# Recurrent time mixing, a top-2 mixture of experts, and final layer normalisation

A Trainium2 kernel in raw Bass, and a series of changes to it. Each change is traced through the code, then its result is given.

Four batches of 1024 tokens pass through two time-mixing layers, a router, eight experts and a final normalisation, and each batch's phases are spread over the periods of other batches by tables such as `TENSOR_MIX` and `POOL_COMBINE`. Pool scatters token rows into `slot_rows` in HBM; the tensor engine turns them and multiplies them by the expert weights, split into high and low parts. The expert outputs gather in the one PSUM bank `ps_o`, `copy_out` on the vector engine moves them to `o_sb`, and SP stores them to `expert_rows`. Pool gathers each token's two expert rows into `picked`, and `gather_sum`, `final_rstd` and `final_norm` work on quarters of two tiles. Every engine runs its own program, and counting semaphores such as `o_made`, `o_copied` and `y_rstd_made` order them, with counts that grow over the batches.

## The inputs

The reference program's inputs, by name, type and shape:

~~~text
L0_attn_h: float32 [4, 1024, 128]
L0_attn_ln_w: float32 [2, 128]
L0_attn_ln_b: float32 [2, 128]
L0_attn_Wk: float32 [2, 128, 128]
L0_attn_Wv: float32 [2, 128, 128]
L0_attn_Wr: float32 [2, 128, 128]
L0_attn_Wo: float32 [2, 128, 128]
L0_ffn_router_w: float32 [128, 8]
L0_ffn_router_b: float32 [8]
L0_ffn_w_c_fc: float32 [8, 128, 512]
L0_ffn_b_c_fc: float32 [8, 1, 512]
L0_ffn_w_gate: float32 [8, 128, 512]
L0_ffn_b_gate: float32 [8, 1, 512]
L0_ffn_w_c_proj: float32 [8, 512, 128]
L0_ffn_b_c_proj: float32 [8, 1, 128]
~~~

## The kernel

This version passes the check below. Parts that the changes do not touch are left out, as marked.

~~~python
from contextlib import ExitStack
import numpy as np
import concourse.bass as bass
from concourse import mybir
ALU = mybir.AluOpType
ACT = mybir.ActivationFunctionType
AX = mybir.AxisListType
F32 = mybir.dt.float32
F32R = mybir.dt.float32r
BF16 = mybir.dt.bfloat16
U32 = mybir.dt.uint32
P = 128
B, T, L = 4, 1024, 2
TILES = T // P
HT = TILES // 2
HALF = HT * P
QUARTERS = 4
QT = TILES // QUARTERS
E, K, H = 8, 2, 512
HC = H // P
CAP = int(1.2 * K * T // E)
COLS = CAP + CAP % 2
PART = 104
PARTS = 3
SLOTS = PART * PARTS
GROUPS = -(-E * SLOTS // (4 * P))
ROWS = GROUPS * 4 * P
POINTS = E * HC
FAR = float(1 << 20)
EPS = 1e-5
DECAY = 0.95
assert CAP <= COLS <= SLOTS and L == 2 and K == 2
RING = 4
OUT_RING = 3
SLOT_RING = 3
TENSOR_HEAD = [("turn", 0, 0), ("kvr", 0, 0), ("turn", 0, 1), ("kvr", 0, 1), ("out", 0, 0), ("out", 0, 1),
# ... lines 37 to 40 left out
SCALAR_HEAD = [("turned", 0, 0), ("high", 0, 0), ("kr", 0, 0), ("turned", 0, 1), ("high", 1, 0), ("kr", 0, 1),
# ... lines 42 to 45 left out
VECTOR_HEAD = [("stats", 0, 0), ("stats", 0, 1), ("norm", 0, 0), ("norm", 0, 1), ("mix", 0, 0), ("mix", 0, 1),
# ... lines 47 to 53 left out
POOL_HEAD = [("rstd", 0, 0), ("rstd", 0, 1), ("low", 0, 0), ("low", 1, 0), ("rstd", 0, 2), ("rstd", 0, 3),
# ... lines 55 to 59 left out
FILL = {("weights", 0, 0): 12, ("turn", 0, 0): 5, ("kvr", 0, 0): 5, ("kvr", 0, 1): 1, ("turn", 0, 2): 11,
        ("kvr", 0, 2): 4, ("kvr", 0, 3): 1, ("turn", 0, 4): 3, ("turn", 0, 5): 6, ("turn", 1, 2): 9, ("kvr", 1, 2): 2,
        ("kvr", 1, 3): 2, ("slots", 0, 0): 10}
TENSOR_MIX = {9: [("turn", 0)], 10: [("kvr", 0)], 12: [("turn", 1)], 13: [("kvr", 1)], 14: [("out", 0)],
              17: [("out", 1)], 18: [("turn", 2)], 20: [("kvr", 2)], 21: [("turn", 3)], 22: [("kvr", 3)],
              24: [("out", 2)], 26: [("out", 3)]}
TENSOR_ROUTE = {2: [("turn", 4)], 3: [("turn", 5)], 4: [("logits", 0)], 5: [("logits", 1)], 8: [("count", 0)]}
SCALAR_MIX = {9: [("turned", 0)], 10: [("kr", 0)], 12: [("turned", 1)], 13: [("kr", 1)], 19: [("turned", 2)],
              20: [("kr", 2)], 21: [("turned", 3)], 23: [("kr", 3)]}
SCALAR_ROUTE = {2: [("turned", 4)], 4: [("turned", 5)], 6: [("lead", 0)]}
VECTOR_MIX = {6: [("norm", 0)], 9: [("norm", 1)], 11: [("mix", 0)], 14: [("mix", 1)], 15: [("add", 0), ("stats", 2)],
# ... lines 71 to 73 left out
VECTOR_AHEAD = {27: [("stats", 0)], 31: [("stats", 1)]}
VECTOR_ROUTE = {0: [("norm", 4)], 1: [("norm", 5)], 4: [("top", 0)], 5: [("top", 1), ("choice", 0)], 8: [("rows", 0)]}
VECTOR_COMBINE = {10: [("gather_sum", 1, 0)], 13: [("final_norm", 1, 0)], 29: [("gather_sum", 1, 1)],
                  31: [("final_norm", 1, 1)], 3: [("gather_sum", 2, 2)], 6: [("final_norm", 2, 2)],
                  7: [("gather_sum", 2, 3)], 9: [("final_norm", 2, 3)]}
VECTOR_COMBINE_LAST = {3: [("gather_sum", 2, 2)], 6: [("final_norm", 2, 2)], 7: [("gather_sum", 2, 3)],
# ... lines 80 to 82 left out
POOL_MIX = {15: [("rstd", 2)], 17: [("rstd", 3)], 26: [("rstd", 4)], 31: [("rstd", 5)]}
POOL_AHEAD = {28: [("rstd", 0)], 31: [("rstd", 1)]}
POOL_ROUTE = {6: [("shares", 0)]}
SCATTER_FROM = 9
GATHERS = {**{p: (2, 12 + p) for p in range(0, 4)}, **{p: (1, p - 4) for p in range(4, 9)},
           **{p: (1, p - 20) for p in range(25, 32)}}
GATHERS_LAST = {**{p: (2, 12 + p) for p in range(0, 4)}, **{p: (1, p - 4) for p in range(4, 20)}}
POOL_COMBINE = {10: [(1, 0)], 29: [(1, 1)], 3: [(2, 2)], 7: [(2, 3)]}
POOL_COMBINE_LAST = {3: [(2, 2)], 7: [(2, 3)], 10: [(1, 0)], 14: [(1, 1)], 18: [(1, 2)], 22: [(1, 3)]}
OUT_STORES = {0: [(2, 1), (2, 2)], 1: [(2, 3)], 2: [(1, 0)]}
OUT_STORES_LAST = {0: [(2, 1), (2, 2)], 1: [(2, 3)], 2: [(1, 0)], 3: [(1, 1)], 4: [(1, 2)], 5: [(1, 3)]}
PROJECTIONS = ({1: (0,), 2: (1,), 3: (2,)}, {2: (0,), 3: (1, 2)})
SLOT_TURNS = {6: (0, 3), 18: (0, 4), 28: (1, 0), 29: (1, 1), 30: (1, 2)}
def nth(b, per, k):
    return b * per + k
def step(b, n):
    return nth(b, 4, n + 1) if n < 4 else nth(b, 2, n - 3)
def mixed_by(b):
    return 4 * (max(b, 1) + 1)
def banks_between(b):
    return 2 if b < 2 else 1
def stored(b, i):
    return len([c for c in range(E * (b + 1)) if c % OUT_RING == i])
def later(b):
    return b > 0
def time_mix_moe(nc, h, ln_w, ln_b, Wk, Wv, Wr, Wo, router_w, router_b, w_fc, b_fc, w_gate, b_gate,
                 w_proj, b_proj, out):
    with ExitStack() as ctx:
        def sb(name, shape, dt=F32):
            return ctx.enter_context(nc.sbuf_tensor(name, shape, dt))
        def sem(name):
            return ctx.enter_context(nc.semaphore(name))
        ident = sb("ident", [P, P])
        upto = sb("upto", [P, P], BF16)
        ones = sb("ones", [P, P], BF16)
        decay = sb("decay", [P, HALF])
        power = sb("power", [P, TILES])
        expert_id = sb("expert_id", [P, TILES * K * E])
        expert_base = sb("expert_base", [P, TILES * K * E])
        lnw_sb = sb("lnw_sb", [P, L])
        lnb_sb = sb("lnb_sb", [P, L])
        w_mix = sb("w_mix", [P, 4 * L, P])
        router_sb = sb("router_sb", [P, E])
        rbias_sb = sb("rbias_sb", [P, E])
        fc_hi = sb("fc_hi", [P, E, H], F32R)
        fc_lo = sb("fc_lo", [P, E, H], F32R)
# ... lines 129 to 173 left out
        pair = [[ctx.enter_context(nc.psum_tensor(f"pair{i}{n}", [P, 512], F32)) for n in "gh"] for i in range(2)]
        ps_o = ctx.enter_context(nc.psum_tensor("ps_o", [P, 512], F32))
        bank = [ctx.enter_context(nc.psum_tensor(f"bank{i}", [P, 512], F32)) for i in range(3)]
        def mix_banks(b, n):
            if banks_between(b) == 2 and n % 2:
                return pair[0][0], pair[0][1], pair[1][0]
            return bank
        def out_bank(b, n):
            if b >= 2:
                return bank[1 + n % 2]
            return pair[1][1] if b == 0 and n % 2 else ps_o
        def route_banks(b):
            return (pair[1][1],) * 3 if b == 0 else bank
        def route_turned(b):
            return picked[:, HT:TILES, :, :].rearrange("p j k d -> p (j k d)") if b == 0 else normT
        slot_rows = nc.dram_tensor("slot_rows", [ROWS, P], F32, kind="Internal").ap()
        expert_rows = [nc.dram_tensor(f"expert_rows{i}", [E * SLOTS, P], F32, kind="Internal").ap()
# ... lines 191 to 244 left out
        g_made = sem("g_made")
        h_made = sem("h_made")
        g_copied = sem("g_copied")
        prod_made = sem("prod_made")
        hidden_made = sem("hidden_made")
        o_made = sem("o_made")
        o_copied = sem("o_copied")
        o_stored = [sem(f"o_stored{i}") for i in range(OUT_RING)]
        gathered = [sem(f"gathered{q}") for q in range(QUARTERS)]
        gathered_tile = [sem(f"gathered_tile{j}") for j in range(QT)]
        tile_step = sem("tile_step")
        part_made = sem("part_made")
        y_made = sem("y_made")
        y_stats_made = sem("y_stats_made")
        y_moments_made = sem("y_moments_made")
        y_shifted_made = sem("y_shifted_made")
        y_rstd_made = sem("y_rstd_made")
        y_normed = sem("y_normed")
        out_stored = [sem(f"out_stored{q}") for q in range(QUARTERS)]
        h_view = h.rearrange("b (j p) d -> b p j d", p=P)
# ... lines 265 to 269 left out
        def _(sp):
            def load_x(b):
                if b >= 2:
                    sp.wait_ge(normed_made[1], nth(b - 2, 2, 2))
                sp.dma_start(x_in[:, b % 2, :, :], h_view[b]).then_inc(x_loaded[b % 2], 16)
            def load_expert(e):
                if e >= 2:
                    sp.wait_ge(weights_split, e - 1)
                sp.dma_start(w_in[:, e % 2, 0:H], w_gate[e]).then_inc(expert_weights_in[e % 2], 16)
                sp.dma_start(w_in[:, e % 2, H:2 * H], w_fc[e]).then_inc(expert_weights_in[e % 2], 16)
            def load_slots(b, groups):
                for g in groups:
                    if g == 0:
                        sp.wait_ge(scattered, nth(b, 16 * TILES * K, 16 * TILES * K))
                        if later(b):
                            sp.wait_ge(slots_turned, nth(b - 1, GROUPS, GROUPS))
                        else:
                            sp.wait_ge(rows_zeroed, 16 * GROUPS)
                    elif g >= SLOT_RING:
                        sp.wait_ge(slots_turned, nth(b, GROUPS, g - SLOT_RING + 1))
                    sp.dma_start(slot_x[:, g % SLOT_RING, :, :], slot_view[g]).then_inc(slots_loaded[g], 16)
            def store_expert(b, e):
                if e == 0 and b >= 2:
                    for q in range(QUARTERS):
                        sp.wait_ge(gathered[q], nth(b - 2, 16 * K * QT, 16 * K * QT))
                sp.wait_ge(o_copied, nth(b, E, e + 1))
                i = (b * E + e) % OUT_RING
                sp.dma_start(expert_view[b % 2][e], o_sb[:, i, :, :]).then_inc(o_stored[i], 16)
            def store_out(b, q):
                sp.wait_ge(y_normed, nth(b, QUARTERS, q + 1))
                sp.dma_start(out_view[b][:, QT * q:QT * q + QT, :],
                             picked[:, QT * q:QT * q + QT, 0, :]).then_inc(out_stored[q], 16)
            def period(b):
                for e in range(E):
                    if e == 5 and b + 1 < B:
                        load_slots(b + 1, range(SLOT_RING))
                    store_expert(b, e)
                    if e == 1 and b + 3 < B:
                        load_x(b + 3)
                    for behind, q in (OUT_STORES if b + 1 < B else OUT_STORES_LAST).get(e, ()):
                        if b >= behind:
                            store_out(b - behind, q)
                    if e == 5 and b + 1 < B:
                        load_slots(b + 1, range(SLOT_RING, GROUPS))
# ... lines 314 to 330 left out
                load_expert(e)
            sp.dma_start(bproj_sb[:, :, :], b_proj.rearrange("e a d -> (e a d)").partition_broadcast(P))\
              .then_inc(bproj_in, 16)
            for e in range(E):
                sp.dma_start(proj_sb[:, e, :, :], w_proj[e].rearrange("(c p) d -> p c d", p=P)).then_inc(proj_in, 16)
            load_x(2)
            load_slots(0, range(GROUPS))
            for b in range(B):
                period(b)
            for q in range(QUARTERS - 1):
                store_out(B - 1, q)
            store_out(B - 1, QUARTERS - 1)
            for q in range(QUARTERS):
                sp.wait_ge(out_stored[q], nth(B, 16, 0))
        @block.tensor
        def _(pe):
            def fill(stage, b, n, ps):
                for _ in range(FILL.get((stage, b, n), 0)):
                    nc.tensor.matmul(ps[:, :].rearrange("p (j d) -> p j d", d=P), ones[:, :],
                                     ones[:, :].rearrange("p (o d) -> p o d", o=1).to_broadcast([P, 4, P]),
                                     start=True, stop=True)
            def turn(b, n):
# ... lines 353 to 372 left out
                for j in range(HT):
                    mm = nc.tensor.transpose(ps[:, P * j:P * j + P], source[:, HT * (n % 2) + j, :], ident[:, :])
                mm.then_inc(turned_ps[last], 1)
            def kvr(b, n):
                half = slice(HALF * (n % 2), HALF * (n % 2) + HALF)
# ... lines 378 to 404 left out
            def out(b, n):
# ... lines 406 to 415 left out
                for j in range(HT):
                    mm = nc.tensor.matmul(out_bank(b, n)[:, P * j:P * j + P],
                                          mixed[:, HALF * (n % 2) + P * j:HALF * (n % 2) + P * j + P],
                                          w_mix[:, 3 * L + n // 2, :], start=True, stop=True)
                mm.then_inc(out_made, 1)
            def logits(b, half):
                pe.wait_ge(router_in, 16 * 2)
# ... lines 423 to 430 left out
                for j in range(HT):
                    t = HT * half + j
                    mm = nc.tensor.matmul(route_banks(b)[2][:, E * t:E * t + E], route_turned(b)[:, P * t:P * t + P],
                                          router_sb[:, :], start=True, stop=True)
                mm.then_inc(logits_made, 1)
            def count(b, _):
                if later(b):
# ... lines 438 to 452 left out
                for j in range(TILES):
                    mm = nc.tensor.matmul(counts[:, :, 1, :], ones[:, :],
                                          chosen[:, j:j + 1, 0, :].to_broadcast([P, TILES, E]),
                                          start=False, stop=(j == TILES - 1), skip_group_check=True)
                mm.then_inc(counts_made, 1)
            stages = {"turn": turn, "kvr": kvr, "out": out, "logits": logits, "count": count}
            def turn_slots(b, g):
                mixed = min(step(b + 1, 3), 4 * B)
                if g == 0:
                    pe.wait_ge(r_copied, mixed)
                    pe.wait_ge(turned_sb[1], step(b, 5))
                if g == 1:
                    pe.wait_ge(k_copied, mixed)
                    pe.wait_ge(x_added, mixed - 1)
                    pe.wait_ge(rows_made, b + 1)
                if g == 2:
                    pe.wait_ge(kv_made, mixed)
                    pe.wait_ge(x_added, mixed)
                    pe.wait_ge(logits_copied, nth(b, 2, 2))
                if g < 2 and later(b):
                    pe.wait_ge(slots_copied, nth(b - 1, GROUPS, 4 + g))
                if g >= 3:
                    pe.wait_ge(slots_copied, nth(b, GROUPS, g - 2))
                if g == 3 and b + 1 < B:
                    pe.wait_ge(turned_sb[1], step(b + 1, 5))
                if g == 4 and b + 1 < B:
                    pe.wait_ge(rows_made, b + 2)
                if g == 4 and b + 2 < B:
                    pe.wait_ge(x_added, step(b + 2, 0))
                fill("slots", b, g, bank[g % 3])
                pe.wait_ge(slots_loaded[g], nth(b, 16, 16))
                for j in range(4):
                    mm = nc.tensor.transpose(bank[g % 3][:, P * j:P * j + P], slot_x[:, g % SLOT_RING, j, :],
                                             ident[:, :])
                mm.then_inc(slots_turned, 1)
            def hidden_pair(b, e, j):
                c = e * HC + j
                cols = slice(e * SLOTS, e * SLOTS + COLS)
                chunk = slice(P * j, P * j + P)
                if j == 0:
                    pe.wait_ge(slots_copied, nth(b, GROUPS, (e * SLOTS + COLS - 1) // (4 * P) + 1))
                    if not later(b):
                        pe.wait_ge(weights_split, e + 1)
# ... lines 496 to 501 left out
                for which, (hi, lo, made) in enumerate(((gate_hi, gate_lo, g_made), (fc_hi, fc_lo, h_made))):
                    ps = pair[c % 2][which][:, 0:COLS]
                    nc.tensor.matmul(ps, hi[:, e, chunk], slotT_hi[:, cols], start=True, stop=False)
                    nc.tensor.matmul(ps, hi[:, e, chunk], slotT_lo[:, cols], start=False, stop=False)
                    nc.tensor.matmul(ps, lo[:, e, chunk], slotT_hi[:, cols], start=False, stop=True).then_inc(made, 1)
            def project(b, e, part):
                if part == 0:
                    pe.wait_ge(hidden_made, nth(b, 2 * E, 2 * e + 2))
                    if e or later(b):
                        pe.wait_ge(o_copied, nth(b, E, e))
                if not later(b) and e == 0 and part == 0:
                    pe.wait_ge(proj_in, 16 * E)
                    pe.wait_ge(x_added, step(1, 3))
                for c in range(HC):
                    mm = nc.tensor.matmul(ps_o[0:PART, P * part:P * part + P],
                                          hidden[:, e % 2, c, PART * part:PART * part + PART], proj_sb[:, e, c, :],
                                          start=(c == 0), stop=(c == HC - 1))
                if part == PARTS - 1:
                    mm.then_inc(o_made, 1)
            def project_last():
                b, e = B - 1, E - 1
                pe.wait_ge(o_copied, nth(b, E, e))
                for c in range(HC):
                    if c % 2 == 0:
                        pe.wait_ge(hidden_made, nth(b, 2 * E, 2 * e + 1 + c // 2))
                    for part in range(PARTS):
                        mm = nc.tensor.matmul(ps_o[0:PART, P * part:P * part + P],
                                              hidden[:, e % 2, c, PART * part:PART * part + PART], proj_sb[:, e, c, :],
                                              start=(c == 0 and part == 0), stop=(c == HC - 1), skip_group_check=True)
                mm.then_inc(o_made, 1)
            def period(b):
                for point in range(POINTS):
                    e, j = divmod(point, HC)
                    hidden_pair(b, e, j)
                    if b + 1 < B:
                        for name, n in TENSOR_ROUTE.get(point, ()):
                            stages[name](b + 1, n)
                    if e > 0:
                        for part in PROJECTIONS[b + 2 < B].get(j, ()):
                            project(b, e - 1, part)
                    if point == 1 and b > 0:
                        for part in range(PARTS):
                            project(b - 1, E - 1, part)
                    if point in SLOT_TURNS:
                        ahead, g = SLOT_TURNS[point]
                        if b + ahead < B:
                            turn_slots(b + ahead, g)
                    if b + 2 < B:
                        for name, n in TENSOR_MIX.get(point, ()):
                            stages[name](b + 2, n)
# ... lines 552 to 554 left out
            for i in range(4 * L):
                mm = nc.tensor.transpose(pair[0][i // 4][:, P * (i % 4):P * (i % 4) + P], w_raw[:, i, :], ident[:, :])
            mm.then_inc(weights_turned, 1)
            for name, b, n in TENSOR_HEAD:
                stages[name](b, n)
            for g in range(3):
                turn_slots(0, g)
            for b in range(B):
                period(b)
            project_last()
        @block.scalar
        def _(act):
            def turned(b, n):
                half = n % 2
                last = n // 4
                act.wait_ge(turned_ps[last], step(b, n))
                if last and later(b):
                    act.wait_ge(r_made, mixed_by(b) - 1 + half)
                elif not last and step(b, n) > 2:
                    act.wait_ge(r_made, step(b, n) - 2)
                if n < 2 and b >= 2:
                    act.wait_ge(logits_made, nth(b - 1, 2, half + 1))
                if last and not later(b):
                    act.wait_ge(weights_turned, 1)
                tokens = slice(HALF * half, HALF * half + HALF)
                if not last:
                    nc.scalar.activation(normT[:, tokens], mix_banks(b, n)[0][:, :], ACT.Identity,
                                         bias=lnb_sb[:, n // 2:n // 2 + 1],
                                         scale=lnw_sb[:, n // 2:n // 2 + 1]).then_inc(turned_sb[0], 1)
                else:
                    nc.scalar.activation(route_turned(b)[:, tokens], route_banks(b)[0][:, :], ACT.Copy)\
                      .then_inc(turned_sb[1], 1)
# ... lines 587 to 601 left out
            def lead(b, _):
                act.wait_ge(gap_made, nth(b, 1, 1))
                if later(b):
                    act.wait_ge(share_made, nth(b - 1, 1, 1))
                nc.scalar.activation(gap_t[:, :], gap[:, :], ACT.Tanh, scale=0.5).then_inc(gap_turned, 1)
            stages = {"turned": turned, "kr": kr, "lead": lead}
            def copy_slots(b, g):
                act.wait_ge(slots_turned, nth(b, GROUPS, g + 1))
                if later(b):
                    act.wait_ge(h_made, nth(b - 1, POINTS, HC * min(E, (4 * P * (g + 1) - 1) // SLOTS + 1)))
                nc.scalar.activation(slotT_hi[:, 4 * P * g:4 * P * g + 4 * P], bank[g % 3][:, :], ACT.Copy)\
                  .then_inc(slots_high, 1)
            def high(e, _):
                act.wait_ge(expert_weights_in[e % 2], 32 * (e // 2 + 1))
                nc.scalar.activation(gate_hi[:, e, :], w_in[:, e % 2, 0:H], ACT.Copy)
                nc.scalar.activation(fc_hi[:, e, :], w_in[:, e % 2, H:2 * H], ACT.Copy).then_inc(weights_high, 1)
# ... lines 618 to 626 left out
            def silu(b, e, i):
                act.wait_ge(prod_made, nth(b, POINTS, e * HC + 2 * i + 2))
                if e >= 2 or later(b):
                    act.wait_ge(o_made, nth(b, E, e - 1))
                nc.scalar.activation(hidden[:, e % 2, 2 * i:2 * i + 2, 0:COLS], prod[:, e % 2, 2 * i:2 * i + 2, :],
                                     ACT.Silu).then_inc(hidden_made, 1)
            stages["high"] = high
            def period(b):
                for point in range(POINTS):
                    e, j = divmod(point, HC)
                    gate_copy(b, e, j)
                    if j == 0 and e > 0:
                        silu(b, e - 1, 1)
                    if point == 0 and b > 0:
                        silu(b - 1, E - 1, 1)
                    if j == 2:
                        silu(b, e, 0)
                    if b + 1 < B:
                        for name, n in SCALAR_ROUTE.get(point, ()):
                            stages[name](b + 1, n)
                    if point in SLOT_TURNS:
                        ahead, g = SLOT_TURNS[point]
                        if b + ahead < B:
                            copy_slots(b + ahead, g)
                    if b + 2 < B:
                        for name, n in SCALAR_MIX.get(point, ()):
                            stages[name](b + 2, n)
# ... lines 654 to 674 left out
        def _(dve):
            def source_of(b, n):
                return (x_in, x_mid, x_in)[n // 2][:, b % 2, :, :]
# ... lines 678 to 693 left out
            def norm_of(b, n):
# ... lines 695 to 699 left out
                if last and b >= RING:
                    dve.wait_ge(y_made, nth(b - RING, QUARTERS, QUARTERS))
                dve.wait_ge(moments_made[last], step(b, n))
                dst = x_ln[:, b % RING, :, :] if last else normed
# ... lines 704 to 712 left out
            def mix(b, n):
# ... lines 714 to 727 left out
                nc.vector.scalar_tensor_tensor(mixed[:, lo:hi], mixed[:, lo:hi], 1.0, kv_sb[:, lo:hi],
                                               ALU.add, ALU.mult).then_inc(mixed_made, 1)
            def add(b, n):
                layer, half = divmod(n, 2)
                tiles = slice(HT * half, HT * half + HT)
# ... lines 733 to 749 left out
            def top(b, half):
                tiles = range(HT * half, HT * half + HT)
                dve.wait_ge(router_in, 16 * 2)
                dve.wait_ge(logits_made, nth(b, 2, half + 1 if later(b) else 2))
                if later(b):
                    dve.wait_ge(top_index_made, nth(b - 1, 2, half + 1))
                nc.vector.tensor_tensor(logit[:, HT * half:HT * half + HT, :],
                                        route_banks(b)[2][:, HT * E * half:HT * E * half + HT * E]
                                        .rearrange("p (j e) -> p j e", e=E),
                                        rbias_sb[:, :].rearrange("p (o e) -> p o e", o=1).to_broadcast([P, HT, E]),
                                        ALU.add).then_inc(logits_copied, 1)
                dve.wait_ge(logits_copied, nth(b, 2, half + 1))
                if later(b):
# ... lines 763 to 792 left out
            def rows(b, _):
# ... lines 794 to 797 left out
                nc.vector.scalar_tensor_tensor(row_in[:, :], counts, float(CAP), expert_base[:, :],
                                               ALU.min, ALU.add).then_inc(rows_step, 1)
                nc.vector.tensor_scalar(row_far[:, :], counts, float(CAP), FAR, ALU.is_gt, ALU.mult)\
                  .then_inc(rows_step, 1)
                dve.wait_ge(rows_step, nth(b, 5, 2))
                nc.vector.tensor_tensor(row_both[:, 0, :, :], row_in[:, :].rearrange("p (c e) -> p c e", e=E),
                                        picks, ALU.mult).then_inc(rows_step, 1)
                nc.vector.tensor_tensor(row_far[:, :], row_far[:, :], row_in[:, :], ALU.add).then_inc(rows_step, 1)
                dve.wait_ge(rows_step, nth(b, 5, 4))
                nc.vector.tensor_tensor(row_both[:, 1, :, :], row_far[:, :].rearrange("p (c e) -> p c e", e=E),
                                        picks, ALU.mult).then_inc(rows_step, 1)
                dve.wait_ge(rows_step, nth(b, 5, 5))
                nc.vector.tensor_reduce(row_f[:, :, :].rearrange("p w c -> p (w c)"),
# ... lines 811 to 813 left out
                if b >= RING:
                    for q in range(QUARTERS):
                        dve.wait_ge(gathered[q], nth(b - RING, 16 * K * QT, 16 * K * QT))
                if later(b):
                    dve.wait_ge(scattered, nth(b - 1, 16 * TILES * K, 16 * TILES * K))
                nc.vector.tensor_copy(row_from[:, b % RING, :], row_f[:, 0, :])
                nc.vector.tensor_copy(row_to[:, :], row_f[:, 1, :]).then_inc(rows_made, 1)
            stages = {"stats": stats_of, "norm": norm_of, "mix": mix, "skip_sum": skip_sum, "add": add, "top": top,
                      "choice": choice, "rows": rows}
            def gather_sum(b, q):
                dve.wait_ge(gathered[q], nth(b, 16 * K * QT, 16 * K * QT))
                dve.wait_ge(share_made, nth(b, 1, 1))
                for j in range(QT * q, QT * q + QT):
                    i = nc.vector.scalar_tensor_tensor(picked[:, j, 0, :], picked[:, j, 0, :],
                                                       share[:, b % RING, j, 0:1],
                                                       x_ln[:, b % RING, j, :], ALU.mult, ALU.add)
                i.then_inc(part_made, 1)
                dve.wait_ge(part_made, nth(b, QUARTERS, q + 1))
                for j in range(QT * q, QT * q + QT):
                    i = nc.vector.scalar_tensor_tensor(picked[:, j, 1, :], picked[:, j, 1, :],
                                                       share[:, b % RING, j, 1:2],
                                                       picked[:, j, 0, :], ALU.mult, ALU.add)
                i.then_inc(y_made, 1)
                dve.wait_ge(y_made, nth(b, QUARTERS, q + 1))
                for j in range(QT * q, QT * q + QT):
                    i = nc.vector.bn_stats(y_stats[:, j, :], picked[:, j, 1, :])
                i.then_inc(y_stats_made, 1)
                dve.wait_ge(y_stats_made, nth(b, QUARTERS, q + 1))
                for j in range(QT * q, QT * q + QT):
                    i = nc.vector.bn_aggr(y_moments[:, j, :], y_stats[:, j, :])
                i.then_inc(y_moments_made, 1)
            def final_norm(b, q):
                dve.wait_ge(y_rstd_made, nth(b, QUARTERS, q + 1))
                dve.wait_ge(y_moments_made, nth(b, QUARTERS, q + 1))
                for j in range(QT * q, QT * q + QT):
                    i = nc.vector.tensor_scalar(picked[:, j, 0, :], picked[:, j, 1, :], y_moments[:, j, 0:1],
                                                y_rstd[:, j:j + 1], ALU.subtract, ALU.mult)
                i.then_inc(y_normed, 1)
            combine_stages = {"gather_sum": gather_sum, "final_norm": final_norm}
            def product(b, e, j):
# ... lines 854 to 858 left out
                if j == 0 and (e >= 2 or later(b)):
                    dve.wait_ge(hidden_made, nth(b, 2 * E, 2 * e - 2))
                nc.vector.scalar_tensor_tensor(prod[:, e % 2, j, :], pair[c % 2][1][:, 0:COLS], bfc_sb[:, e, j:j + 1],
                                               gate_s[:, c % 2, :], ALU.add, ALU.mult).then_inc(prod_made, 1)
            def copy_out(b, e):
                dve.wait_ge(o_made, nth(b, E, e + 1))
                dve.wait_ge(bproj_in, 16)
                c = b * E + e
                if c >= OUT_RING:
                    dve.wait_ge(o_stored[c % OUT_RING], 16 * (c // OUT_RING))
                nc.vector.tensor_tensor(o_sb[:, c % OUT_RING, :, :],
                                        ps_o[0:PART, 0:PARTS * P].rearrange("p (i d) -> p i d", d=P),
                                        bproj_sb[0:PART, e:e + 1, :].to_broadcast([PART, PARTS, P]), ALU.add)\
                  .then_inc(o_copied, 1)
            def gather_sum_tiles(b, q):
                for n in range(QT):
                    j = QT * q + n
                    dve.wait_ge(gathered_tile[n], 16 * K)
                    nc.vector.scalar_tensor_tensor(picked[:, j, 0, :], picked[:, j, 0, :], share[:, b % RING, j, 0:1],
                                                   x_ln[:, b % RING, j, :], ALU.mult, ALU.add).then_inc(tile_step, 1)
                    dve.wait_ge(tile_step, 3 * n + 1)
                    nc.vector.scalar_tensor_tensor(picked[:, j, 1, :], picked[:, j, 1, :], share[:, b % RING, j, 1:2],
                                                   picked[:, j, 0, :], ALU.mult, ALU.add).then_inc(tile_step, 1)
                    dve.wait_ge(tile_step, 3 * n + 2)
                    nc.vector.bn_stats(y_stats[:, j, :], picked[:, j, 1, :]).then_inc(tile_step, 1)
                    dve.wait_ge(tile_step, 3 * n + 3)
                    i = nc.vector.bn_aggr(y_moments[:, j, :], y_stats[:, j, :])
                i.then_inc(y_moments_made, 1)
            def period(b):
                for point in range(POINTS):
                    e, j = divmod(point, HC)
                    if j == 0 and e > 1:
                        copy_out(b, e - 2)
                    if point in (0, 2) and b > 0:
                        copy_out(b - 1, E - 2 + point // 2)
                    product(b, e, j)
                    if point in SLOT_TURNS:
                        ahead, g = SLOT_TURNS[point]
                        if b + ahead < B:
                            slots_low(b + ahead, g)
                    for name, behind, q in (VECTOR_COMBINE if b + 1 < B else VECTOR_COMBINE_LAST).get(point, ()):
                        if b >= behind:
                            combine_stages[name](b - behind, q)
                    if b + 1 < B:
                        for name, n in VECTOR_ROUTE.get(point, ()):
                            stages[name](b + 1, n)
                    if b + 2 < B:
                        for name, n in VECTOR_MIX.get(point, ()):
                            stages[name](b + 2, n)
                    if b + 3 < B:
                        for name, n in VECTOR_AHEAD.get(point, ()):
                            stages[name](b + 3, n)
            nc.vector.memset(decay[:, :], DECAY).then_inc(vector_consts, 1)
            nc.vector.memset(hidden[:, :, :, :], 0.0).then_inc(vector_consts, 1)
            dve.wait_ge(vector_consts, 2)
            for name, b, n in VECTOR_HEAD:
                stages[name](b, n)
            for g in range(3):
                slots_low(0, g)
            for b in range(B):
                period(b)
            copy_out(B - 1, E - 2)
            copy_out(B - 1, E - 1)
            for q in range(QUARTERS - 1):
                gather_sum(B - 1, q)
            gather_sum_tiles(B - 1, QUARTERS - 1)
            for q in range(QUARTERS):
                final_norm(B - 1, q)
        @block.gpsimd
        def _(pool):
            def rstd_of(b, n):
                norm, half = divmod(n, 2)
                r, last = b % 2, n // 4
                tiles = slice(HT * half, HT * half + HT)
                pool.wait_ge(moments_made[last], step(b, n))
                nc.gpsimd.tensor_scalar(shifted[:, r, norm, tiles],
                                        moments[:, r, norm, tiles, 1:2].rearrange("p j o -> p (j o)"),
                                        EPS, None, ALU.add).then_inc(shifted_made[last], 1)
                pool.wait_ge(shifted_made[last], step(b, n))
                nc.gpsimd.tensor_tensor(rstd[:, r, norm, tiles], shifted[:, r, norm, tiles], power[:, 0:HT], ALU.pow)\
                  .then_inc(rstd_made[last], 1)
            def shares(b, _):
                pool.wait_ge(gap_turned, nth(b, 1, 1))
                if b >= RING:
                    pool.wait_ge(y_made, nth(b - RING, QUARTERS, QUARTERS))
                nc.gpsimd.tensor_scalar(share[:, b % RING, :, 0:1].rearrange("p j o -> p (j o)"), gap_t[:, :], 0.5, 0.5,
                                        ALU.mult, ALU.add)
                nc.gpsimd.tensor_scalar(share[:, b % RING, :, 1:2].rearrange("p j o -> p (j o)"), gap_t[:, :],
                                        -0.5, 0.5, ALU.mult, ALU.add).then_inc(share_made, 1)
            def scatter(b, c):
                if c == 0:
                    pool.wait_ge(rows_made, nth(b, 1, 1))
                    pool.wait_ge(normed_made[1], step(b, 5))
                    if later(b):
                        for g in range(GROUPS):
                            pool.wait_ge(slots_loaded[g], nth(b - 1, 16, 16))
                    else:
                        pool.wait_ge(rows_zeroed, 16 * GROUPS)
                nc.gpsimd.indirect_dma_start(
                    out=slot_rows, out_offset=bass.IndirectOffsetOnAxis(ap=row_to[:, c:c + 1], axis=0),
                    in_=x_ln[:, b % RING, c // K, :], in_offset=None, bounds_check=ROWS - 1, oob_is_err=False)\
                  .then_inc(scattered, 16)
            def scatter_tile(b, j):
                for c in range(K * j, K * j + K):
                    scatter(b, c)
            def low(e, _):
                pool.wait_ge(weights_high, e + 1)
                nc.gpsimd.tensor_tensor(gate_lo[:, e, :], w_in[:, e % 2, 0:H], gate_hi[:, e, :].bitcast(F32),
                                        ALU.subtract)
# ... lines 968 to 970 left out
            def gather(b, c):
                j, k = divmod(c, K)
                q = j // QT
                if c == 0:
                    for i in range(OUT_RING):
                        pool.wait_ge(o_stored[i], 16 * stored(b, i))
                    if not later(b):
                        pool.wait_ge(weights_turned, 1)
                        pool.wait_ge(logits_made, 2)
                if later(b) and c % (K * QT) == 0:
                    pool.wait_ge(out_stored[q], nth(b, 16, 0))
                nc.gpsimd.indirect_dma_start(
                    out=picked[:, j, k, :], out_offset=None, in_=expert_rows[b % 2],
                    in_offset=bass.IndirectOffsetOnAxis(ap=row_from[:, b % RING, c:c + 1], axis=0),
                    bounds_check=E * SLOTS - 1, oob_is_err=False)\
                  .then_inc(gathered_tile[j % QT] if b + 1 == B and q + 1 == QUARTERS else gathered[q], 16)
            def final_rstd(b, q, quarters=1):
                tiles = slice(QT * q, QT * (q + quarters))
                pool.wait_ge(y_moments_made, nth(b, QUARTERS, q + quarters))
                if later(b):
                    pool.wait_ge(y_normed, nth(b, QUARTERS, 0))
                nc.gpsimd.tensor_scalar(y_shifted[:, tiles],
                                        y_moments[:, tiles, 1:2].rearrange("p j o -> p (j o)"),
                                        EPS, None, ALU.add).then_inc(y_shifted_made, 1)
                pool.wait_ge(y_shifted_made, nth(b, QUARTERS, q + 1) if quarters == 1 and q + 1 < QUARTERS or b + 1 < B else nth(b, QUARTERS, 1 if quarters > 1 else 2))
                nc.gpsimd.tensor_tensor(y_rstd[:, tiles], y_shifted[:, tiles], power[:, 0:QT * quarters], ALU.pow)\
                  .then_inc(y_rstd_made, quarters)
            def pace(b, point):
                if nth(b, POINTS, point):
                    pool.wait_ge(prod_made, nth(b, POINTS, point))
            def period(b):
                gathers, rstds = (GATHERS, POOL_COMBINE) if b + 1 < B else (GATHERS_LAST, POOL_COMBINE_LAST)
                for point in range(POINTS):
                    if point in gathers and b >= gathers[point][0]:
                        pace(b, point)
                        gather(b - gathers[point][0], gathers[point][1])
                    if b + 1 < B and 0 <= point - SCATTER_FROM < K * TILES:
                        pace(b, point)
                        scatter(b + 1, point - SCATTER_FROM)
                    for behind, q in rstds.get(point, ()):
                        if b >= behind:
                            final_rstd(b - behind, q)
                    if b + 1 < B:
                        for name, n in POOL_ROUTE.get(point, ()):
                            stages[name](b + 1, n)
                    if b + 2 < B:
                        for name, n in POOL_MIX.get(point, ()):
                            stages[name](b + 2, n)
                    if b + 3 < B:
                        for name, n in POOL_AHEAD.get(point, ()):
                            stages[name](b + 3, n)
            nc.gpsimd.memset(slot_x[:, 0, :, :], 0.0).then_inc(zeroed, 1)
            nc.gpsimd.memset(ident[:, :], 0.0).then_inc(pool_consts, 1)
            nc.gpsimd.memset(ones[:, :], 1.0).then_inc(consts_made, 1)
            nc.gpsimd.memset(power[:, :], -0.5).then_inc(consts_made, 1)
            nc.gpsimd.memset(upto[:, :], 1.0).then_inc(pool_consts, 1)
            pool.wait_ge(pool_consts, 2)
            nc.gpsimd.affine_select(out=ident[:, :], in_=ident[:, :], compare_op=ALU.not_equal, fill=1.0, base=0,
                                    pattern=[[-1, P]], channel_multiplier=1).then_inc(consts_made, 1)
            nc.gpsimd.affine_select(out=upto[:, :], in_=upto[:, :], compare_op=ALU.is_ge, fill=0.0, base=0,
                                    pattern=[[1, P]], channel_multiplier=-1).then_inc(consts_made, 1)
            nc.gpsimd.iota(expert_id[:, :], pattern=[[0, TILES * K], [1, E]], base=0, channel_multiplier=0,
                           allow_small_or_imprecise_dtypes=True).then_inc(consts_made, 1)
            nc.gpsimd.iota(expert_base[:, :], pattern=[[0, TILES * K], [SLOTS, E]], base=-1, channel_multiplier=0,
                           allow_small_or_imprecise_dtypes=True).then_inc(consts_made, 1)
            pool.wait_ge(consts_made, 6)
            for name, b, n in POOL_HEAD:
                stages[name](b, n)
            for b in range(B):
                period(b)
            for c in range(K * TILES):
                gather(B - 1, c)
            final_rstd(B - 1, 0, QUARTERS - 1)
            final_rstd(B - 1, QUARTERS - 1)
_INPUTS = ["L0_attn_h", "L0_attn_ln_w", "L0_attn_ln_b", "L0_attn_Wk", "L0_attn_Wv", "L0_attn_Wr", "L0_attn_Wo",
           "L0_ffn_router_w", "L0_ffn_router_b", "L0_ffn_w_c_fc", "L0_ffn_b_c_fc", "L0_ffn_w_gate",
           "L0_ffn_b_gate", "L0_ffn_w_c_proj", "L0_ffn_b_c_proj"]
def kernel(**inputs):
    import concourse.bacc as bacc
    from concourse.bass_utils import run_bass_kernel_spmd
    nc = bacc.Bacc("TRN2", target_bir_lowering=False, num_devices=1)
    arrays, args = {}, []
    for name in _INPUTS:
        a = np.ascontiguousarray(inputs[name])
        arrays[f"in_{name}"] = a
        args.append(nc.dram_tensor(f"in_{name}", a.shape, mybir.dt.from_np(a.dtype), kind="ExternalInput").ap())
    args.append(nc.dram_tensor("out_0", (B, T, P), F32, kind="ExternalOutput").ap())
# ... lines 1058 to 1061 left out
~~~

## The check

Each version is built for the chip and then run in the instruction-level simulator with its race detector on. The run must end, and the outputs must be finite and agree with the reference within bounds. A version can fail by a data race (a PSUM bank conflict among them), a semaphore race, a deadlock, NaN or inf, wrong values, a read of memory that it has not written, or a refusal by the build. The simulator fills memory that was never written with NaN and refuses most reads of bytes that still belong to an earlier tile.

## Change 1, to the kernel above

~~~diff
--- before.py
+++ after.py
@@ -992,9 +992,9 @@
                 nc.gpsimd.tensor_scalar(y_shifted[:, tiles],
                                         y_moments[:, tiles, 1:2].rearrange("p j o -> p (j o)"),
                                         EPS, None, ALU.add).then_inc(y_shifted_made, 1)
-                pool.wait_ge(y_shifted_made, nth(b, QUARTERS, q + 1) if quarters == 1 and q + 1 < QUARTERS or b + 1 < B else nth(b, QUARTERS, 1 if quarters > 1 else 2))
-                nc.gpsimd.tensor_tensor(y_rstd[:, tiles], y_shifted[:, tiles], power[:, 0:QT * quarters], ALU.pow)\
-                  .then_inc(y_rstd_made, quarters)
+                pool.wait_ge(y_shifted_made, nth(b, QUARTERS, q + 1))
+                nc.gpsimd.tensor_tensor(y_rstd[:, tiles], y_shifted[:, tiles], power[:, 0:QT], ALU.pow)\
+                  .then_inc(y_rstd_made, 1)
             def pace(b, point):
                 if nth(b, POINTS, point):
                     pool.wait_ge(prod_made, nth(b, POINTS, point))
@@ -1040,8 +1040,8 @@
                 period(b)
             for c in range(K * TILES):
                 gather(B - 1, c)
-            final_rstd(B - 1, 0, QUARTERS - 1)
-            final_rstd(B - 1, QUARTERS - 1)
+            for q in range(QUARTERS):
+                final_rstd(B - 1, q)
 _INPUTS = ["L0_attn_h", "L0_attn_ln_w", "L0_attn_ln_b", "L0_attn_Wk", "L0_attn_Wv", "L0_attn_Wr", "L0_attn_Wo",
            "L0_ffn_router_w", "L0_ffn_router_b", "L0_ffn_w_c_fc", "L0_ffn_b_c_fc", "L0_ffn_w_gate",
            "L0_ffn_b_gate", "L0_ffn_w_c_proj", "L0_ffn_b_c_proj"]
~~~

The change makes the final batch compute its reciprocal standard deviations one quarter at a time, where one `final_rstd` call covered three quarters, and drops the wide form's wait and increment. Two things are to be checked: whether each `y_shifted_made` wait is reached only once the matching `y_shifted` write has landed, and whether `y_rstd_made` reaches each count awaited in `final_norm` only after that quarter of `y_rstd` is written.

In the periods, `POOL_COMBINE` and `POOL_COMBINE_LAST` call `final_rstd` four times for each of batches 0 to 2, each call raising `y_shifted_made` and `y_rstd_made` by one, 12 in all. In the tail b is 3, and `for q in range(QUARTERS):` makes four more calls. `nth(b, QUARTERS, q + 1)` asks for 13, 14, 15 and 16. When pool stands at the wait for 13 + q it has issued exactly 13 + q increments, so the count needs every one, this quarter's `y_shifted` write included.

Each `pow` writes QT = 2 tiles of `y_rstd` and adds one. By the Trainium skill's GPSIMD Engine Reference, each core finishes its share of one Pool instruction before the next, and completion needs all eight cores, so the four completions come in order of q. `final_norm(3, q)` awaits 13 + q, its own quarter's `pow`.

The `y_moments_made` counts 13 to 16 come from `gather_sum` and `gather_sum_tiles`, all ahead of the tail's first `final_norm`, so no circle forms.

Verdict: it passes the check.

Result: the version passed the check.

## Change 2, to the kernel above

~~~diff
--- before.py
+++ after.py
@@ -561,7 +561,8 @@
                 turn_slots(0, g)
             for b in range(B):
                 period(b)
-            project_last()
+            for part in range(PARTS):
+                project(B - 1, E - 1, part)
         @block.scalar
         def _(act):
             def turned(b, n):
~~~

The change replaces the `project_last` call at the end of the tensor program with one `project` call per part for the last expert. Two things are to be checked: whether the `hidden_made` and `o_copied` waits in `project` cover all that its matmuls read and overwrite, and whether the start flags in `ps_o` leave each part with its full sum when `o_made` rises.

For b = 3 and e = 7, part 0 waits for `hidden_made` at `nth(b, 2 * E, 2 * e + 2)`, 64. `silu` adds one per call, two calls per expert in order, so 64 means both halves of `hidden[:, 1, ...]` are written; `project_last` awaited the same 64 at c = 2. The wait on `o_copied` is for `nth(b, E, e)`, 31, so `copy_out` of expert 6 has read `ps_o`. That copy needs `o_made` 31, given by `project(b, e - 1, part)` inside the last period, ahead of the new loop. Parts 1 and 2 stand behind part 0's waits in the same queue.

In `project` every part has `start=(c == 0)`, and all three parts lie in one bank over 104 partitions. By the Trainium skill's PSUM page, such a start clears the written-bits of the whole bank on those quadrants and leaves the data. Matmuls complete in program order, so part 0 has all HC = 4 terms before part 1's start, and part 1 before part 2's. The increment sits on the final matmul of part 2 and gives 32, which `copy_out(B - 1, E - 1)` awaits with all twelve matmuls done.

Verdict: it passes the check.

Result: the version passed the check.

## Change 3, to the kernel above

~~~diff
--- before.py
+++ after.py
@@ -528,7 +528,8 @@
                         mm = nc.tensor.matmul(ps_o[0:PART, P * part:P * part + P],
                                               hidden[:, e % 2, c, PART * part:PART * part + PART], proj_sb[:, e, c, :],
                                               start=(c == 0 and part == 0), stop=(c == HC - 1), skip_group_check=True)
-                mm.then_inc(o_made, 1)
+                        if c == HC - 1:
+                            mm.then_inc(o_made, 1)
             def period(b):
                 for point in range(POINTS):
                     e, j = divmod(point, HC)
~~~

The change makes `project_last` increment `o_made` on the final matmul of each of the three parts, where one increment followed the whole loop. Two things are to be checked: whether the count that `copy_out` awaits for the last expert is reached only after all three parts of `ps_o` are complete, and whether the tensor engine and the vector engine never access the `ps_o` bank together.

Each of the first 31 expert passes adds one to `o_made` through `project`, under `if part == PARTS - 1:`. In `project_last` the loop over `c` is the outer one and the loop over `part` the inner one. With c = 3 the three final matmuls therefore run as part 0, 1, 2, and now each adds one: 32, 33, 34. `copy_out(B - 1, E - 1)` awaits `nth(b, E, e + 1)`, which is 24 + 8 = 32. That count stands when part 0's final matmul completes, while parts 1 and 2 still lack their c = 3 term.

The released `tensor_tensor` reads `ps_o[0:PART, 0:PARTS * P]`, 384 columns holding all three parts. The other waits of `copy_out`, `bproj_in` and `o_stored[c % OUT_RING]`, count DMAs and order none of these matmuls. So the vector read is unordered against the final writes of parts 1 and 2, in the same bank and the same 104 partitions. By the Trainium skill's PSUM page, such a pair, if the two overlap in time, raises a collision and mostly spoils the read. The missing terms in those two parts are a second fault of the same early count; the unordered access is met before any value is compared.

Verdict: it fails with a data race.

Result: the version failed with a data race.

~~~text
PsumBankConflict: PSUM bank conflict (core 0): DVE READ(ps_o) and the earlier PE WRITE(ps_o) both use PSUM bank 4, partitions 0-31, and nothing orders them: the earlier instruction is PE instruction #1643 and engine DVE is only synchronized with PE instructions through #1641. Two engines may not access one 2048-byte PSUM bank within the same 32-partition quadrant at the same time, reads included and whether or not their bytes overlap (here partitions 0-103 on PE and 0-103 on DVE): the bank is one single-ported RAM per partition and the hardware does not arbitrate. On trn2 the NEFF runs to completion and NRT reports TRAINIUM_NC_ERROR_TYPE_PSUM_COLLISION (NRT_EXEC_COMPLETED_WITH_ERR, code 1004), a colliding read can return corrupted data and a colliding Activation or DVE write is mostly dropped; measured for every pairing of a PE write, an Activation read or write and a DVE read or write in one block, clean across quadrants and across banks. Order the two with a semaphore wait, or put them on different banks. (neuron-cc's scheduler fences such pairs, in a pass concourse does not run; Tile serializes the accesses to each PSUM bank.)
[cut]
~~~
